# A change to a kernel

A Trainium2 kernel in raw Bass. Each change is traced through the code before it is run; then its result is given, and at the end why.

## The inputs

From the reference program:

~~~python
kernel_name = 'mk_decoder_preln_d2_seqx_r8_535db0'
~~~

The reference program's inputs, by name, type and shape:

~~~text
x: float32 [8, 128, 256]
ctx_2048: float32 [8, 128, 256]
L0_attn_W_down_kv: float32 [64, 256]
L0_attn_b_down_kv: float32 [64]
L0_attn_W_up_k: float32 [128, 64]
L0_attn_b_up_k: float32 [128]
L0_attn_W_up_v: float32 [128, 64]
L0_attn_b_up_v: float32 [128]
L0_attn_W_down_q: float32 [64, 256]
L0_attn_b_down_q: float32 [64]
L0_attn_W_up_q: float32 [128, 64]
L0_attn_b_up_q: float32 [128]
L0_attn_W_qr: float32 [1024, 64]
L0_attn_b_qr: float32 [1024]
L0_attn_W_kr: float32 [64, 256]
L0_attn_b_kr: float32 [64]
L0_attn_W_fc: float32 [256, 128]
L0_attn_b_fc: float32 [256]
L0_xattn_Wq: float32 [256, 256]
L0_xattn_Wk: float32 [256, 256]
L0_xattn_Wv: float32 [256, 256]
L0_ffn_factors: float32 [8, 256, 256]
L0_ffn_bias: float32 [256]
L1_attn_w_i: float32 [256, 256]
L1_attn_w_f: float32 [256, 256]
L1_attn_w_g: float32 [256, 256]
L1_attn_w_o: float32 [256, 256]
L1_attn_s_i: float32 [256]
L1_attn_s_f: float32 [256]
L1_attn_s_g: float32 [256]
L1_attn_s_o: float32 [256]
L1_attn_g_norm_w: float32 [256]
L1_xattn_Wq: float32 [256, 256]
L1_xattn_bq: float32 [256]
L1_xattn_Wkv: float32 [256, 512]
L1_xattn_bkv: float32 [512]
L1_xattn_Wp: float32 [256, 256]
L1_xattn_bp: float32 [256]
L1_ffn_w_router: float32 [64, 256]
L1_ffn_w_gate: float32 [64, 256, 192]
L1_ffn_w_up: float32 [64, 256, 192]
L1_ffn_w_down: float32 [64, 192, 256]
L1_ffn_w_sh_gate: float32 [256, 192]
L1_ffn_w_sh_up: float32 [256, 192]
L1_ffn_w_sh_down: float32 [192, 256]
~~~

## The kernel

This version passes the check below. Parts that the changes do not touch are left out, as marked.

~~~python
from contextlib import ExitStack
import concourse.bass as bass
from concourse import mybir
F32 = mybir.dt.float32
BF16 = mybir.dt.bfloat16
U16 = mybir.dt.uint16
U32 = mybir.dt.uint32
ALU = mybir.AluOpType
ACT = mybir.ActivationFunctionType
AX = mybir.AxisListType
P = 128
NT = 8
D = 256
KT = D // P
TOK = NT * P
# ... lines 16 to 18 left out
AH, ROPE, AC = 16, 64, 8
A_SCALE = 1.0 / (16 + 64) ** 0.5
BH, BD = 32, 8
EH, ED = 16, 16
NE, TOPK, CAP, HID = 64, 4, 32, 192
NG = NE // 4
PAIR = 2 * 2 * 2 * HID + 3 * D
W_COLS = {}
_at = 0
for _n, _w in [("dq", 128), ("dkv", 64), ("kr", 128), ("krs", 128), ("bq", 256), ("bkv", 512), ("wi", 256),
               ("wf", 256), ("wg", 256), ("wo", 256), ("eq", 256), ("ekv", 512), ("ep", 256), ("rt", 64),
               ("sgu", 384)]:
    W_COLS[_n] = (_at, _w)
    _at += _w
# ... lines 33 to 39 stand in the diff
B_ALL = _at
R_COLS = {}
_at = 0
for _n, _w in [("uv", 128), ("fc", 256), ("mix", 256), ("eq", 256), ("ek", 256), ("ep", 256)]:
    R_COLS[_n] = (_at, _w)
    _at += _w
# ... lines 46 to 52 stand in the diff
C_ALL = _at
def program(nc, x, ctx_in, w256, w64, wup, wfc, bcol, brow, cst, factors, experts, shdown, out):
    with ExitStack() as ctx:
        def sb(name, shape, dt=F32):
            return ctx.enter_context(nc.sbuf_tensor(name, shape, dt))
        sems = {}
        def S(name):
            if name not in sems:
                sems[name] = ctx.enter_context(nc.semaphore(name))
            return sems[name]
        xs = sb("xs", [P, NT, D])
        hrow = sb("hrow", [P, NT, D])
        hT = sb("hT", [P, KT, TOK])
# ... lines 66 to 79 left out
        def take(cols, dt=F32, shape=None, **kw):
            n = cols if dt == F32 else (cols + 1) // 2
            v = ar[:, place[0]:place[0] + n]
            place[0] += n
            assert place[0] <= ARENA, place[0]
            if dt != F32:
                v = v.bitcast(dt)
            return v.rearrange(shape, **kw) if shape else v
        ps = ctx.enter_context(nc.psum_tensor("ps", [P, 8 * BANK], F32))
        def bank(i, n=1):
            return ps[:, i * BANK:(i + n) * BANK]
        def w(name, kt, a=0, b=None):
            at, n = W_COLS[name]
            return W[:, kt, at + a:at + (n if b is None else b)]
        def bcol_(name, i=0):
            return bc[:, B_COLS[name][0] + i:B_COLS[name][0] + i + 1]
        def row(name):
            at, n = R_COLS[name]
            return br[:, at:at + n]
        def const(name):
            at, n = C_COLS[name]
            return cs[:, at:at + n]
# ... lines 102 to 118 stand in the diff
        a_o = take(128)
        a_kcr = a_p.rearrange("p b h n -> p (b h n)")[:, 0:TOK]
# ... lines 121 to 137 stand in the diff
        fac = take(8 * 512, shape="p (r n) -> p r n", r=8)
        b_e = b_raw.rearrange("p s t d -> p (s t d)").rearrange("p (u h n) -> p u h n", u=4, h=8)
        place[0] = 0
        d_f = take(KT * TOK, shape="p (k n) -> p k n", k=KT)
        d_n = take(KT * TOK, shape="p (k n) -> p k n", k=KT)
        d_i = take(KT * TOK, shape="p (k n) -> p k n", k=KT)
        d_g = take(KT * TOK, shape="p (k n) -> p k n", k=KT)
        d_u = take(KT * TOK, shape="p (k n) -> p k n", k=KT)
        d_h = take(KT * TOK, shape="p (k n) -> p k n", k=KT)
# ... lines 147 to 202 left out
        pw = sb("pw", [P, NG])
        tokr = sb("tokr", [P, NG])
        tokf = sb("tokf", [P, NG])
# ... lines 206 to 216 stand in the diff
            eng.wait_ge(S("E_uTP"), n + 1)
            if n >= 3:
                eng.wait_ge(S("E_oP"), n - 2)
            o, i = e_uT[:, n % 3, :, :].rearrange("p k n -> p (k n)"), bank(6).bitcast(U16)
            if on_scalar(n):
                eng.activation(o, i, ACT.Copy).then_inc(S("E_uT"), 1)
# ... lines 223 to 225 left out
        def _(sp):
            sp.dma_start(xs[:], x.rearrange("t p d -> p t d")).then_inc(S("x_in"), 16)
            sp.dma_start(ctxr, ctx_in.rearrange("t p d -> p t d")).then_inc(S("ctx_in"), 16)
            sp.dma_start(cs[:], cst).then_inc(S("cst_in"), 16)
            sp.dma_start(bc[:], bcol).then_inc(S("bc_in"), 16)
            n = W_COLS["bq"][0]
# ... lines 232 to 238 stand in the diff
            sp.dma_start(shd[:], shdown).then_inc(S("shd_in"), 16)
            sp.wait_ge(S("A_x"), NT)
            sp.dma_start(fac, factors).then_inc(S("fac_in"), 16)
            sp.wait_ge(S("E_k4T"), 8)
            sp.wait_ge(S("E_q4T"), NT)
            sp.wait_ge(S("E_v"), 2)
            for i in range(EARLY):
                sp.dma_start(slots[i], experts[i]).then_inc(S(f"slot{i // 2}"), 16)
            sp.wait_ge(S("ln_row"), NT * LNS)
            h_rows = h_dram.rearrange("(t p) d -> p t d", p=P)
            sp.dma_start(h_rows[:, :, 0:D], hrow[:]).then_inc(S("h_out"), 16)
            for i in range(EARLY, MID):
                sp.dma_start(slots[i], experts[i]).then_inc(S(f"slot{i // 2}"), 16)
            sp.wait_ge(S("F_wG"), 1)
            sp.dma_start(h_rows[:, :, D:D + NE], f_wG).then_inc(S("h_out"), 16)
            sp.wait_ge(S("F_tokP"), 1)
            for i in range(MID, SLOTS):
                sp.dma_start(slots[i], experts[i]).then_inc(S(f"slot{i // 2}"), 16)
            for g in range(NG):
                for i in range(SLOTS + 2 * g, min(SLOTS + 2 * g + 2, NE // 2)):
                    if i % 2 == 0:
                        sp.wait_ge(S("F_yP"), g + 1)
                    sp.dma_start(slots[i % SLOTS], experts[i]).then_inc(S(f"slot{i % SLOTS // 2}"), 16)
            for t in range(NT):
                sp.wait_ge(S("F_x"), t // 2 + 1)
                sp.dma_start(out[t], xs[:, t, :]).then_inc(S("out"), 16)
            sp.wait_ge(S("out"), 16 * NT)
        @block.gpsimd
        def _(pool):
# ... lines 268 to 300 stand in the diff
                    pool.wait_ge(S("C_fac"), r - 1)
                pool.tensor_tensor(fac[:, 0, :], fac[:, 0, :], fac[:, r, :], ALU.add).then_inc(S("C_fac"), 1)
            pool.wait_ge(S("D_x"), NT)
            pool.memset(e_k4[:, :, :, 3, :], 0.0).then_inc(S("E_0"), 1)
            pool.wait_ge(S("E_0"), 1)
            for s in range(2):
                if s:
                    pool.wait_ge(S("E_0"), 2)
                r = slice(64 * (1 - s), 64 * (1 - s) + 64)
# ... lines 310 to 326 left out
        def _(pe):
            def mm(o, l, r, start=True, stop=True, **kw):
                return pe.matmul(o, l, r, start=start, stop=stop, **kw)
# ... lines 330 to 337 left out
            def norm_columns(k):
                def wait(t):
                    pe.wait_ge(S("ln_row"), NT * k + t + 1)
                to_columns(hrow if k != ROUND else hrow, "ln_T", wait)
            pe.wait_ge(S("cst_in"), 16)
# ... lines 343 to 347 left out
            pe.wait_ge(S("hT"), 4)
            def columns(name, a, b, src, c, o, n=None):
                for k in range(KT):
                    i = mm(o, w(name, k, a, b), src[:, k, 512 * c:512 * c + 512], k == 0, k == KT - 1)
# ... lines 352 to 358 stand in the diff
                columns("kr", 0, 128, hT, c, bank(c), "A_krP")
                columns("krs", 0, 128, hT, c, bank(2 + c), "A_krP")
            pe.wait_ge(S("wA2_in"), 48)
            pe.wait_ge(S("A_cq"), 2)
            pe.wait_ge(S("A_ckv"), 2)
            for c in range(2):
                mm(bank(4 + c), wups[0:64, 0:128], a_cq[0:64, 512 * c:512 * c + 512]).then_inc(S("A_qcP"), 1)
            for c in range(2):
                mm(bank(6 + c), wups[0:64, 128:256], a_ckv[0:64, 512 * c:512 * c + 512]).then_inc(S("A_kcP"), 1)
            pe.wait_ge(S("A_kt"), 4)
            for t in range(NT):
                i = mm(bank(t // 4)[:, tok(t % 4)], a_ckv[0:64, tok(t)], wups[0:64, 256:384])
# ... lines 371 to 401 stand in the diff
                        pe.wait_ge(S("A_pT"), n - 1)
                    for j in range(4):
                        i = pe.transpose(bank(g % 2)[:, tok(j)], a_p[:, b % 2, 4 * g + j, :], ident)
                    i.then_inc(S("A_pTP"), 1)
            def a_values(b):
                if b > 0:
                    pe.wait_ge(S("A_oT"), b)
# ... lines 409 to 415 stand in the diff
                pe.wait_ge(S("A_oT"), b + 1)
                if b > 0:
                    pe.wait_ge(S("A_o2T"), b)
                for g in range(4):
                    i = pe.transpose(bank(3)[:, tok(g)], a_oT[:, tok(g)], ident)
                i.then_inc(S("A_o1P"), 1)
# ... lines 422 to 449 stand in the diff
                    pe.wait_ge(S("A_x"), t - 3)
                mm(bank(4 + t % 4)[:, 0:D], a_o2T[:, tok(t)], wfcs).then_inc(S("A_fc"), 1)
            norm_columns(1)
            pe.wait_ge(S("hT"), 8)
            pe.wait_ge(S("wB_in"), 16)
            for t in range(NT):
                if t >= 4:
                    pe.wait_ge(S("B_q"), t - 3)
                for k in range(KT):
                    i = mm(bank(4 + t % 4)[:, 0:D], hT[:, k, tok(t)], w("bq", k), k == 0, k == 1)
                i.then_inc(S("B_qP"), 1)
            for t in range(NT):
                pe.wait_ge(S("B_q"), t + 5 if t < 4 else 8)
                if t >= 4:
                    pe.wait_ge(S("B_k"), t - 3)
                    pe.wait_ge(S("B_ka"), t - 3)
                for k in range(KT):
                    i = mm(bank(4 + t % 4), ctxT[:, k, tok(t)], w("bkv", k), k == 0, k == 1)
                i.then_inc(S("B_kP"), 1)
            to_columns(b_raw[:, 1], "B_kTP", lambda t: pe.wait_ge(S("B_kn"), t + 1))
            pe.wait_ge(S("B_kT"), 4)
            to_columns(b_raw[:, 0], "B_qTP", lambda t: pe.wait_ge(S("B_qn"), t + 1))
# ... lines 472 to 486 stand in the diff
                m = n // 2
                pe.wait_ge(S("B_e"), n + 1)
                if u == 0 and m >= 2:
# ... lines 490 to 496 stand in the diff
                pe.wait_ge(S("B_oT"), m + 1)
                if m >= 2:
                    pe.wait_ge(S("B_o"), m - 1)
                for g in range(4):
                    i = pe.transpose(bank(6 + m % 2)[:, tok(g)], b_oT[:, m % 2, tok(g)], ident)
# ... lines 502 to 512 left out
            pe.wait_ge(S("hT"), 12)
# ... lines 514 to 521 left out
            pe.wait_ge(S("hT"), 16)
# ... lines 523 to 569 left out
            pe.wait_ge(S("hT"), 20)
# ... lines 571 to 645 left out
            pe.wait_ge(S("hT"), 24)
# ... lines 647 to 702 left out
            def experts_up(g):
# ... lines 704 to 707 left out
                for k in range(KT):
                    for e in range(4):
                        s = slots[(2 * g + e // 2) % SLOTS]
                        at = (e % 2) * 4 * HID + k * 2 * HID
                        i = mm(bank(g % 2)[32 * e:32 * e + 32, 0:2 * HID], xgT[:, g % 3, k, 32 * e:32 * e + 32],
                               s[:, at:at + 2 * HID], k == 0, k == 1, tile_position=(0, 32 * e),
                               skip_group_check=True)
                i.then_inc(S("F_upP"), 1)
            def experts_down(g):
# ... lines 717 to 723 left out
                for e in range(4):
                    s = slots[(2 * g + e // 2) % SLOTS]
                    at = 8 * HID + (e % 2) * D
                    mm(o[32 * e:32 * e + 32, 0:D], hgT[:, b, 0, 32 * e:32 * e + 32], s[:, at:at + D], True, False,
                       tile_position=(0, 32 * e), skip_group_check=True)
                for e in range(4):
                    s = slots[(2 * g + e // 2) % SLOTS]
                    r = slice(64 * (e % 2), 64 * (e % 2) + 64)
                    at = 8 * HID + 2 * D
                    i = mm(o[32 * e:32 * e + 32, 0:D], hgT[r, b, 1, 32 * e:32 * e + 32], s[r, at:at + D], False, True,
                           tile_position=(64 * (e % 2), 32 * e), skip_group_check=True)
                i.then_inc(S("F_yP"), 1)
            def to_tokens(g):
                pe.wait_ge(S("F_y"), g + 1)
                pe.wait_ge(S("F_to"), g + 1)
                for t in range(NT):
                    i = mm(to_stream(t), f_to[:, g % 3, tok(t)], yg[:, g % 2, :], False, g == NG - 1,
                           skip_group_check=True)
# ... lines 742 to 759 left out
        def _(act):
            def copy(o, i, n, scale=1.0):
                return act.activation(o, i, ACT.Copy, scale=scale).then_inc(S(n), 1)
            def norm_sd(k):
                act.wait_ge(S("ln_mv"), NT * (k + 1))
                act.activation(sd[:], mv[:, :, 1], ACT.Sqrt, bias=eps[:, 0:1]).then_inc(S("ln_sd"), 1)
            def norm_T(k):
                for n in (0, 2):
                    act.wait_ge(S("ln_T"), 4 * k + n + 1)
                    c = n // 2
                    copy(hT[:, 0, 512 * c:512 * c + 512], bank(n), "hT")
            act.wait_ge(S("eps"), 2)
            for n in (0, 2):
                act.wait_ge(S("ctx_P"), n + 1)
                copy(ctxT[:, 0, 512 * (n // 2):512 * (n // 2) + 512], bank(n), "ctxT")
            norm_sd(0)
            norm_T(0)
            act.wait_ge(S("bc_in"), 16)
# ... lines 778 to 785 stand in the diff
                               bias=bcol_("dkv")[0:64]).then_inc(S("A_ckv"), 1)
            for c in range(2):
# ... lines 788 to 793 stand in the diff
                    act.wait_ge(S("A_pTP"), 4 * (b - 2) + 2 * u + 2)
                for g in (2 * u, 2 * u + 1):
                    for j in range(4):
                        h = 4 * g + j
                        i = act.activation(a_p[:, b % 2, h, :], bank(4 + g)[:, tok(j)], ACT.Exp,
                                           bias=a_nm[:, b, h:h + 1])
                i.then_inc(S("A_p"), 1)
            def a_pT_copy(b, g):
                act.wait_ge(S("A_pTP"), 4 * b + g + 1)
# ... lines 803 to 821 stand in the diff
                act.wait_ge(S(ready), t + 1)
                n = NT * s + t
                act.activation(b_raw[:, s, t, :], bank(4 + t % 4)[:, 0:D], ACT.Copy)
# ... lines 825 to 827 left out
            for t in range(NT):
                b_part(0, t, "B_qP", "B_q")
            for t in range(NT):
                b_part(1, t, "B_kP", "B_ka")
# ... lines 832 to 842 stand in the diff
                    act.wait_ge(S("B_oP"), n - 3)
                u = n % 2
                act.activation(b_e[:, n % 4, :, :], bank(2 * u, 2).rearrange("p (h n) -> p h n", h=8), ACT.Exp,
                               scale=BD ** -0.5).then_inc(S("B_e"), 1)
# ... lines 847 to 858 left out
            for n in range(8, 12):
                k, c = (n - 8) // 2, n % 2
                act.wait_ge(S("D_P"), n + 1)
                act.activation(d_out(d_g, k, c), bank(4 + n % 4), ACT.Sigmoid,
                               scale=bcol_("sg", k)).then_inc(S("D_g"), 1)
            act.wait_ge(S("D_ms"), 1)
            act.activation(d_r[:, 1, :], d_r[:, 0, :], ACT.Sqrt, bias=eps[:, 0:1]).then_inc(S("D_sd"), 1)
            for n in range(4):
                k, c = n // 2, n % 2
                act.wait_ge(S("E_vP"), n + 1)
                act.activation(e_vf[:, k, 512 * c:512 * c + 512], bank(n), ACT.Identity,
                               bias=bcol_("ev", k)).then_inc(S("E_vf"), 1)
# ... lines 871 to 928 left out
        def _(dve):
# ... lines 930 to 934 left out
            def norm(k):
# ... lines 936 to 942 left out
                if k != ROUND:
                    for t in range(NT):
                        dve.tensor_scalar(hrow[:, t, :], xs[:, t, :], mv[:, t, 0:1], rs[:, t:t + 1], ALU.subtract,
                                          ALU.mult).then_inc(S("ln_row"), 1)
                else:
# ... lines 948 to 954 left out
                    for t in range(NT):
                        dve.tensor_scalar(hrow[:, t, :], hrow[:, t, :], MAGIC, 1.0 / 256, ALU.subtract,
                                          ALU.mult).then_inc(S("ln_row"), 1)
                for n in (1, 3):
                    dve.wait_ge(S("ln_T"), 4 * k + n + 1)
                    c = n // 2
                    dve.tensor_copy(hT[:, 1, 512 * c:512 * c + 512], bank(n)).then_inc(S("hT"), 1)
            dve.wait_ge(S("cst_in"), 16)
# ... lines 963 to 970 left out
            def table(name, n=4):
                return const(name).unsqueeze(1).to_broadcast([P, n, P])
            def rows4(v):
                return v.rearrange("p (b n) -> p b n", b=4)
            for c in range(2):
                dve.wait_ge(S("A_krP"), 2 * c + 2)
                dve.scalar_tensor_tensor(rows4(a_kst[:, 512 * c:512 * c + 512]), rows4(bank(c)), bcol_("kr"),
                                         table("kc"), ALU.add, ALU.mult).then_inc(S("A_kt"), 1)
                dve.scalar_tensor_tensor(rows4(a_t1[:, c, :]), rows4(bank(2 + c)), bcol_("krs"),
                                         table("ks"), ALU.add, ALU.mult).then_inc(S("A_kt"), 1)
            dve.wait_ge(S("A_kt"), 4)
# ... lines 982 to 1013 stand in the diff
                    dve.wait_ge(S("A_o1P"), b)
                dve.tensor_copy(a_oT, bank(2)).then_inc(S("A_oT"), 1)
            def a_out(b):
                dve.wait_ge(S("A_o1P"), b + 1)
                o = bank(3).rearrange("p (h d) -> p h d", d=32)
# ... lines 1019 to 1046 stand in the diff
                dve.tensor_reduce(b_ss[:, s, t * BH:(t + 1) * BH],
# ... lines 1048 to 1054 stand in the diff
            for s in (1, 0):
                for t in range(NT):
                    v = b_raw[:, s, t, :].rearrange("p (h d) -> p h d", d=BD)
# ... lines 1058 to 1068 stand in the diff
                    dve.wait_ge(S("B_o1P"), m - 1)
                dve.tensor_copy(b_oT[:, m % 2, :], bank(4 + m % 2)).then_inc(S("B_oT"), 1)
            def b_norm(m):
# ... lines 1072 to 1074 left out
                link(dve.reciprocal(b_rd[:, m % 2, :], o[:, :, BD]))
                dve.tensor_tensor(b_o[:, m % 2, :].rearrange("p (h d) -> p h d", d=BD), o[:, :, 0:BD],
                                  b_rd[:, m % 2, :].unsqueeze(2).to_broadcast([P, 16, BD]),
# ... lines 1078 to 1080 left out
                dve.tensor_tensor(v, v, b_o[:, m % 2, :], ALU.add).then_inc(S("B_x"), 1)
# ... lines 1082 to 1091 left out
            for t in range(NT):
                dve.wait_ge(S("C_P"), t + 1)
                dve.scalar_tensor_tensor(xs[:, t, :], bank(4 + t % 4)[:, 0:D], 8 ** -0.5, xs[:, t, :], ALU.mult,
                                         ALU.add).then_inc(S("C_x"), 1)
# ... lines 1096 to 1133 left out
            for t in range(NT):
# ... lines 1135 to 1138 left out
                dve.tensor_tensor(xs[:, t, :], xs[:, t, :], y, ALU.add).then_inc(S("D_x"), 1)
            def by_head(v):
                return v.rearrange("p (h d) -> p h d", d=ED)
            for t in range(NT):
                dve.wait_ge(S("E_kP"), t + 1)
                dve.tensor_tensor(e_kf[:, t * D:(t + 1) * D], bank(4 + t % 4)[:, 0:D], row("ek"),
                                  ALU.add).then_inc(S("E_kf"), 1)
# ... lines 1146 to 1179 left out
            for t in range(NT):
                dve.wait_ge(S("E_qP"), t + 1)
                q = e_qf[:, t % 2, :]
                dve.tensor_tensor(q, bank(4 + t % 2)[:, 0:D], row("eq"), ALU.add).then_inc(S("E_qf"), 1)
# ... lines 1184 to 1203 left out
            def e_max(n):
# ... lines 1205 to 1207 left out
                dve.tensor_scalar(e_bi[:, n:n + 1], e_nm[:, n:n + 1], e_sq[:, t, h:h + 1], LN255, ALU.mult,
                                  ALU.add).then_inc(S("E_bi"), 1)
# ... lines 1210 to 1225 left out
            for t in range(NT):
                dve.wait_ge(S("E_P"), t + 1)
                dve.tensor_tensor(xs[:, t, :], bank(2 + t % 2)[:, 0:D], xs[:, t, :], ALU.add).then_inc(S("E_x"), 1)
            dve.wait_ge(S("E_x"), NT)
            norm(5)
            dve.tensor_copy(f_utb, const("ut")).then_inc(S("F_cb"), 1)
# ... lines 1232 to 1244 left out
                i = dve.tensor_tensor(f_oh[:, t, :, :], const("iote").unsqueeze(1).to_broadcast([P, 4, NE]),
                                      ixf[:, t, 0:4].unsqueeze(2).to_broadcast([P, 4, NE]), ALU.is_equal)
            link(i)
            for t in range(NT):
                with nc.allow_low_precision("zeros and ones"):
                    dve.tensor_reduce(f_mask[:, t, :], f_oh[:, t, :, :].rearrange("p k e -> p e k"), AX.X,
                                      ALU.add).then_inc(S("F_mask"), 1)
# ... lines 1252 to 1289 left out
            def place_weights(g):
                dve.wait_ge(S(f"F_xg{g % 4}"), 16 * (g // 4 + 1))
                link(dve.tensor_tensor(f_pw[:, g % 2, :], xg[:, g % 4, D + 4 * g:D + 4 * g + 4], const("pm"), ALU.mult))
                dve.tensor_reduce(pw[:, g:g + 1], f_pw[:, g % 2, :], AX.X, ALU.add).then_inc(S("F_pw"), 1)
# ... lines 1294 to 1304 left out
            for b in range(NT // 2):
                dve.wait_ge(S("F_allP"), b + 1)
                v = xs[:, 2 * b:2 * b + 2, :].rearrange("p t d -> p (t d)")
                dve.tensor_tensor(v, v, bank(4 + b), ALU.add).then_inc(S("F_x"), 1)
def _tables():
    import numpy as np
    theta = (1.0 / 10000.0 ** (np.arange(0, ROPE, 2, dtype=np.float32) / np.float32(ROPE))).astype(np.float32)
    ang = np.arange(P, dtype=np.float32)[:, None] * theta[None, :]
    c = np.repeat(np.sin(ang), 2, axis=-1).T.astype(np.float32)
    s = np.repeat(np.cos(ang), 2, axis=-1).T.astype(np.float32)
    s[0::2] *= -1
    c, s = np.concatenate([c, c]), np.concatenate([s, s])
    k = np.float32(A_SCALE)
    mask = (np.arange(P)[:, None] // 8 % 4 == np.arange(4)[None, :]).astype(np.float32)
# ... lines 1319 to 1325 stand in the diff
    import concourse.bacc as bacc
    from concourse.bass_utils import run_bass_kernel_spmd
# ... lines 1328 to 1335 stand in the diff
    kr = a["L0_attn_W_kr"].T
    kvw = np.concatenate([a["L0_xattn_Wk"][0::2], a["L0_xattn_Wv"][0::2], a["L0_xattn_Wk"][1::2],
                          a["L0_xattn_Wv"][1::2]]).T
    w256 = np.concatenate([rows(m) for m in (
        np.concatenate([dq, dq], 1), a["L0_attn_W_down_kv"].T, np.concatenate([kr, kr], 1),
        np.concatenate([kr[:, swap], kr[:, swap]], 1), a["L0_xattn_Wq"].T, kvw, a["L1_attn_w_i"],
# ... lines 1342 to 1362 stand in the diff
                           a["L1_xattn_bkv"][:D], a["L1_xattn_bp"]])
    factors = a["L0_ffn_factors"].reshape(8, KT, P, D).transpose(2, 0, 1, 3).reshape(P, 8, KT * D)
    gu = np.concatenate([a["L1_ffn_w_gate"], a["L1_ffn_w_up"]], 2).reshape(NE // 2, 2, KT, P, 2 * HID)
    gu = gu.transpose(0, 3, 1, 2, 4).reshape(NE // 2, P, 8 * HID)
    dn = a["L1_ffn_w_down"].reshape(NE // 2, 2, HID, D)
    experts = np.concatenate([gu, dn[:, 0, :P], dn[:, 1, :P], dn[:, :, P:].reshape(NE // 2, P, D)], axis=2)
    shdown = np.zeros((P, 2, D), np.float32)
    shdown[:, 0] = a["L1_ffn_w_sh_down"][:P]
    shdown[0:HID - P, 1] = a["L1_ffn_w_sh_down"][P:]
    arrays = {"x": a["x"], "ctx": a["ctx_2048"], "w256": w256, "w64": w64, "wup": wup, "wfc": wfc, "bcol": bcol,
              "brow": brow, "cst": _tables(), "factors": factors, "experts": experts, "shdown": shdown}
    arrays = {f"in_{k}": np.ascontiguousarray(v) for k, v in arrays.items()}
# ... lines 1375 to 1380 left out
~~~

## The check

Each version is built for the chip and then run in the instruction-level simulator with its race detector on. The run must end, and the outputs must be finite and agree with the reference within bounds. A version can fail by a data race, a semaphore race, a deadlock, NaN or inf, wrong values, a read of memory that it has not written, or a refusal by the build. The simulator fills memory that was never written with NaN and refuses most reads of bytes that still belong to an earlier tile.

## Change 1, to the kernel above

~~~diff
--- before.py
+++ after.py
@@ -33,7 +33,7 @@
 W_ALL = _at
 B_COLS = {}
 _at = 0
-for _n, _w in [("dq", 1), ("dkv", 1), ("kr", 1), ("krs", 1), ("uq", 1), ("uk", 1), ("qr", 8), ("qrs", 8),
+for _n, _w in [("dq", 1), ("dkv", 1), ("kr", 1), ("krs", 1), ("uq", 1), ("uk", 1),
                ("ev", 2), ("si", 2), ("sf", 2), ("sg", 2), ("so", 2), ("gn", 2)]:
     B_COLS[_n] = (_at, _w)
     _at += _w
@@ -46,7 +46,7 @@
 R_ALL = _at
 C_COLS = {}
 _at = 0
-for _n, _w in [("id", 128), ("ut", 128), ("qc", 128), ("qs", 128), ("kc", 128), ("ks", 128), ("mask", 4),
+for _n, _w in [("id", 128), ("ut", 128), ("qt", 128), ("kc", 128), ("ks", 128), ("mask", 4),
                ("pm", 4), ("iote", 64), ("one", 1)]:
     C_COLS[_n] = (_at, _w)
     _at += _w
@@ -102,17 +102,19 @@
         ident = const("id")
         def tok(t, n=1):
             return slice(t * P, (t + n) * P)
+        def heads(v, n, d):
+            return v[:, :, 0:n * (d + 1)].rearrange("p t (h d) -> p t h d", h=n)
         place[0] = 0
         ctxr = take(NT * D, shape="p (t d) -> p t d", t=NT)
         place[0] = 0
         a_cq = take(TOK)
         a_ckv = take(TOK)
-        a_qc = take(TOK)
+        a_qc = take(4 * TOK, shape="p (g n) -> p g n", g=4)
         a_kst = take(TOK)
-        a_t1 = take(4 * 512, shape="p (b n) -> p b n", b=4)
-        a_q = take(8 * 512, shape="p (j n) -> p j n", j=8)
+        a_t1 = take(2 * 512, shape="p (b n) -> p b n", b=2)
+        a_q = take(2 * AH * 2 * P, shape="p (s h n) -> p s h n", s=2, h=AH)
         a_kc = take(4 * TOK, shape="p (j n) -> p j n", j=4)
-        a_v = take(NT * AH * 32, shape="p (b h d) -> p b h d", b=NT, h=AH)
+        a_v = take(NT * (AH * (AC + 1) + 32), shape="p (b n) -> p b n", b=NT)
         a_p = take(2 * 2048, shape="p (b h n) -> p b h n", b=2, h=AH)
         a_pT = take(4 * 512, shape="p (g n) -> p g n", g=4)
         a_oT = take(512)
@@ -121,17 +123,17 @@
         a_o2T = take(TOK)
         a_nm = take(NT * AH, shape="p (b h) -> p b h", b=NT)
         a_rd = take(AH)
-        w64s = take(1024)
+        w64s = take(2 * AH * ROPE)
         wups = take(384)
         wfcs = take(256)
         place[0] = 0
         b_raw = take(2 * NT * D, shape="p (s t d) -> p s t d", s=2, t=NT)
         b_sq = take(4 * D, shape="p (s d) -> p s d", s=4)
         b_ss = take(2 * NT * BH, shape="p (s n) -> p s n", s=2)
-        b_qT = take(KT * TOK, shape="p (k n) -> p k n", k=KT)
+        b_qM = take(4 * KT * TOK, shape="p (g k n) -> p g k n", g=4, k=KT)
         b_kT = take(KT * TOK, shape="p (k n) -> p k n", k=KT)
         b_kM = take(KT * 4 * TOK, shape="p (k j n) -> p k j n", k=KT, j=4)
-        b_v = take(NT * BH * 32, shape="p (t h d) -> p t h d", t=NT, h=BH)
+        b_v = take(NT * (BH * (BD + 1) + 32), shape="p (t n) -> p t n", t=NT)
         b_oT = take(2 * 512, shape="p (b n) -> p b n", b=2)
         b_rd = take(2 * 16, shape="p (b n) -> p b n", b=2)
         b_o = take(2 * P, shape="p (b n) -> p b n", b=2)
@@ -206,11 +208,11 @@
         toki = sb("toki", [P, NG], U32)
         shd = sb("shd", [P, 2, D])
         h_dram = nc.dram_tensor("h_dram", (TOK, D + NE), F32, kind="Internal").ap()
+        PIECES = NT // 2 * AH // 2
+        AHEAD = 12
         LNS = 6
         ROUND = 3
         block = ctx.enter_context(nc.Block())
-        def head_of(g, j):
-            return 2 * j + g % 2 + 8 * (g // 2)
         def on_scalar(n):
             return n % 2 == 1
         def e_turned(eng, n):
@@ -232,7 +234,7 @@
             sp.dma_start(W[:, :, 0:n], w256[:, :, 0:n]).then_inc(S("wA_in"), 16)
             sp.dma_start(br[:], brow.partition_broadcast(P)).then_inc(S("br_in"), 16)
             sp.wait_ge(S("ctxT"), 4)
-            sp.dma_start(w64s, w64).then_inc(S("wA2_in"), 16)
+            sp.dma_start(w64s[0:ROPE + 1, :], w64).then_inc(S("wA2_in"), 16)
             sp.dma_start(wups, wup).then_inc(S("wA2_in"), 16)
             sp.dma_start(wfcs, wfc).then_inc(S("wA2_in"), 16)
             sp.dma_start(W[:, :, n:W_ALL], w256[:, :, n:W_ALL]).then_inc(S("wB_in"), 16)
@@ -268,33 +270,22 @@
             pool.memset(eps[:, 0:1], 1e-5).then_inc(S("eps"), 1)
             pool.memset(eps[:, 1:2], 1e-6).then_inc(S("eps"), 1)
             pool.wait_ge(S("ctxT"), 4)
-            pool.memset(a_v, 0.0).then_inc(S("A_v0"), 1)
+            pool.memset(heads(a_v, AH, AC)[:, :, :, AC:AC + 1], 1.0).then_inc(S("A_v0"), 1)
             pool.wait_ge(S("A_v0"), 1)
-            pool.memset(a_v[:, :, :, AC:AC + 1], 1.0).then_inc(S("A_v0"), 1)
-            pool.wait_ge(S("A_kc"), 2)
-            pool.wait_ge(S("cst_in"), 16)
-            for j in range(4):
-                pool.tensor_scalar(a_kc[:, j, :], a_kcr, const("mask")[:, j:j + 1], None,
-                                   ALU.mult).then_inc(S("A_kM"), 1)
-            for n in range(16):
-                c, j = n // 8, n % 8
-                pool.wait_ge(S("A_t"), 2 * (n + 1))
-                if c == 1:
-                    pool.wait_ge(S("A_S"), 2 * 4)
-                b = (n % 2) * 2
-                pool.tensor_tensor(a_q[:, j, :], a_t1[:, b, :], a_t1[:, b + 1, :], ALU.add).then_inc(S("A_q"), 1)
+            pool.memset(a_cq[ROPE:ROPE + 1, :], 1.0).then_inc(S("A_v0"), 1)
+            pool.wait_ge(S("A_v0"), 2)
+            pool.memset(a_v[:, :, AH * (AC + 1):], 0.0).then_inc(S("A_v0"), 1)
+            pool.wait_ge(S("A_v0"), 3)
+            pool.memset(a_qc, 0.0).then_inc(S("A_v0"), 1)
             pool.wait_ge(S("br_in"), 16)
             for t in range(NT):
                 pool.tensor_tensor(xs[:, t, :], xs[:, t, :], row("fc"), ALU.add).then_inc(S("A_xb"), 1)
             pool.wait_ge(S("A_x"), NT)
-            pool.memset(b_v, 0.0).then_inc(S("B_v0"), 1)
+            pool.memset(b_qM, 0.0).then_inc(S("B_v0"), 1)
             pool.wait_ge(S("B_v0"), 1)
-            pool.memset(b_v[:, :, :, BD:BD + 1], 1.0).then_inc(S("B_v0"), 1)
-            pool.wait_ge(S("B_kT"), 4)
-            for k in range(KT):
-                for j in range(4):
-                    pool.tensor_scalar(b_kM[:, k, j, :], b_kT[:, k, :], const("mask")[:, j:j + 1], None,
-                                       ALU.mult).then_inc(S("B_kM"), 1)
+            pool.memset(heads(b_v, BH, BD)[:, :, :, BD:BD + 1], 1.0).then_inc(S("B_v0"), 1)
+            pool.wait_ge(S("B_v0"), 2)
+            pool.memset(b_v[:, :, BH * (BD + 1):], 0.0).then_inc(S("B_v0"), 1)
             pool.wait_ge(S("fac_in"), 16)
             for r in range(1, 8):
                 if r > 1:
@@ -352,7 +343,7 @@
                 if n:
                     i.then_inc(S(n), 1)
             for c in range(2):
-                columns("dq", 0, 128, hT, c, bank(4 + c), "A_cqP")
+                columns("dq", 0, 64, hT, c, bank(4 + c)[0:64], "A_cqP")
             for c in range(2):
                 columns("dkv", 0, 64, hT, c, bank(6 + c)[0:64], "A_ckvP")
             for c in range(2):
@@ -371,31 +362,25 @@
                 if t % 4 == 3:
                     i.then_inc(S("A_vP"), 1)
             pe.wait_ge(S("A_v"), 2)
-            def rotated(c):
-                for j in range(8):
-                    n = 8 * c + j
-                    b = 2 * (n % 2)
-                    if n >= 2:
-                        pe.wait_ge(S("A_t"), 2 * (n - 1))
-                    mm(bank(b), w64s[0:64, tok(j)], a_cq[0:64, 512 * c:512 * c + 512]).then_inc(S("A_qP"), 1)
-                    mm(bank(b + 1), w64s[64:128, tok(j)], a_cq[64:128, 512 * c:512 * c + 512],
-                       tile_position=(64, 0)).then_inc(S("A_qP"), 1)
+            def rotated(p):
+                for i in range(2):
+                    h = 2 * (p % 8) + i
+                    m = mm(bank(p % 2)[:, 256 * i:256 * i + 256], w64s[0:ROPE + 1, tok(h)],
+                           a_cq[0:ROPE + 1, 256 * (p // 8):256 * (p // 8) + 256])
+                m.then_inc(S("A_qP"), 1)
             def a_scores(b, u):
                 if b > 0:
                     pe.wait_ge(S("A_p"), 2 * (b - 1) + u + 1)
+                pe.wait_ge(S("A_q"), 8 * (b // 2 + 1))
                 for g in (2 * u, 2 * u + 1):
-                    r = slice(32 * g, 32 * g + 32)
-                    mm(bank(4 + g), a_qc[r, tok(b)], a_kc[r, :, tok(b)], True, False, skip_group_check=True,
-                       tile_position=(32 * g, 0))
-                for j in range(4):
-                    for g in (2 * u, 2 * u + 1):
-                        h = head_of(g, j)
-                        r = slice(64 * (h % 2), 64 * (h % 2) + 64)
-                        i = mm(bank(4 + g)[:, tok(j)], a_q[r, h // 2, tok(b % 4)], a_kst[r, tok(b)], False, j == 3,
-                               skip_group_check=True, tile_position=(64 * (h % 2), 0))
+                    mm(bank(4 + g), a_qc[:, g, tok(b)], a_kc[:, :, tok(b)], True, False, skip_group_check=True)
+                    for j in range(4):
+                        i = mm(bank(4 + g)[:, tok(j)], a_q[:, b // 2 % 2, 4 * g + j, tok(b % 2)], a_kst[:, tok(b)],
+                               False, j == 3, skip_group_check=True)
                 i.then_inc(S("A_S"), 1)
             def a_turn(b, u):
                 pe.wait_ge(S("A_p"), 2 * b + u + 1)
+                pe.wait_ge(S("A_q"), min(PIECES, AHEAD + 4 * b + 2 * u))
                 for g in (2 * u, 2 * u + 1):
                     n = 4 * b + g
                     if n >= 2:
@@ -409,7 +394,7 @@
                 for g in range(4):
                     pe.wait_ge(S("A_pT"), 4 * b + g + 1)
                     for j in range(4):
-                        i = mm(bank(2)[32 * j:32 * j + 32, tok(g)], a_v[:, b, head_of(g, j), :],
+                        i = mm(bank(2)[32 * j:32 * j + 32, tok(g)], a_v[:, b, (AC + 1) * (4 * g + j):(AC + 1) * (4 * g + j) + 32],
                                a_pT[:, g, tok(j)], tile_position=(0, 32 * j))
                 i.then_inc(S("A_oP"), 1)
             def a_out1(b):
@@ -422,28 +407,31 @@
             def a_out2(b):
                 pe.wait_ge(S("A_o"), b + 1)
                 pe.transpose(bank(3)[:, 0:P], a_o, ident).then_inc(S("A_o2P"), 1)
-            for half in range(2):
-                if half == 1:
-                    pe.wait_ge(S("A_o2T"), 4)
-                    pe.wait_ge(S("A_pT"), 16)
-                rotated(half)
-                if half == 0:
-                    pe.wait_ge(S("A_qc"), 2)
-                    pe.wait_ge(S("A_kM"), 4)
-                    pe.wait_ge(S("A_k"), 2)
-                pe.wait_ge(S("A_q"), 8 * (half + 1))
+            pe.wait_ge(S("A_v0"), 4)
+            for p in range(AHEAD):
+                if p >= 2:
+                    pe.wait_ge(S("A_q"), p - 1)
+                rotated(p)
+            pe.wait_ge(S("A_qc"), 2)
+            pe.wait_ge(S("A_kM"), 4)
+            pe.wait_ge(S("A_k"), 2)
+            for u in range(2):
+                a_scores(0, u)
+            for b in range(NT):
                 for u in range(2):
-                    a_scores(4 * half, u)
-                for b in range(4 * half, 4 * half + 4):
-                    for u in range(2):
-                        a_turn(b, u)
-                        if b % 4 > 0:
-                            (a_out1, a_out2)[u](b - 1)
-                        if b % 4 < 3:
-                            a_scores(b + 1, u)
-                    a_values(b)
-                a_out1(b)
-                a_out2(b)
+                    a_turn(b, u)
+                    if b + 1 < NT:
+                        a_scores(b + 1, u)
+                    for i in range(2):
+                        p = AHEAD + 4 * b + 2 * u + i
+                        if p < PIECES:
+                            pe.wait_ge(S("A_pT"), 4 * b + 2 * u + i + 1)
+                            rotated(p)
+                    if b > 0:
+                        (a_out1, a_out2)[u](b - 1)
+                a_values(b)
+            a_out1(NT - 1)
+            a_out2(NT - 1)
             pe.wait_ge(S("A_o2T"), NT)
             for t in range(NT):
                 if t >= 4:
@@ -472,15 +460,14 @@
             pe.wait_ge(S("B_qT"), 4)
             pe.wait_ge(S("B_kM"), 8)
             pe.wait_ge(S("B_k"), NT)
+            pe.wait_ge(S("B_v0"), 3)
             def b_scores(n):
                 t, f, u = n // 4, n // 2 % 2, n % 2
                 if n >= 2:
                     pe.wait_ge(S("B_e"), n - 1)
                 for j in range(4):
                     for g in (2 * u, 2 * u + 1):
-                        r = slice(32 * g, 32 * g + 32)
-                        i = mm(bank(g)[:, tok(j)], b_kM[r, f, j, tok(t)], b_qT[r, f, tok(t)],
-                               tile_position=(32 * g, 0))
+                        i = mm(bank(g)[:, tok(j)], b_kM[:, f, j, tok(t)], b_qM[:, g, f, tok(t)])
                 i.then_inc(S("B_S"), 1)
             def b_values(n):
                 t, f, u = n // 4, n // 2 % 2, n % 2
@@ -490,7 +477,8 @@
                     pe.wait_ge(S("B_oT"), m - 1)
                 for g in (2 * u, 2 * u + 1):
                     for j in range(4):
-                        i = mm(bank(4 + m % 2)[32 * j:32 * j + 32, tok(g)], b_v[:, t, 16 * f + 4 * g + j, :],
+                        at = (BD + 1) * (16 * f + 4 * g + j)
+                        i = mm(bank(4 + m % 2)[32 * j:32 * j + 32, tok(g)], b_v[:, t, at:at + 32],
                                b_e[:, n % 4, 4 * (g % 2) + j, :], tile_position=(0, 32 * j))
                 i.then_inc(S("B_oP"), 1)
             def b_out(m):
@@ -778,8 +766,8 @@
             act.wait_ge(S("ctxT"), 4)
             for c in range(2):
                 act.wait_ge(S("A_cqP"), c + 1)
-                act.activation(a_cq[:, 512 * c:512 * c + 512], bank(4 + c), ACT.Identity,
-                               bias=bcol_("dq")).then_inc(S("A_cq"), 1)
+                act.activation(a_cq[0:64, 512 * c:512 * c + 512], bank(4 + c)[0:64], ACT.Identity,
+                               bias=bcol_("dq")[0:64]).then_inc(S("A_cq"), 1)
             for c in range(2):
                 act.wait_ge(S("A_ckvP"), c + 1)
                 act.activation(a_ckv[0:64, 512 * c:512 * c + 512], bank(6 + c)[0:64], ACT.Identity,
@@ -788,6 +776,9 @@
                 act.wait_ge(S("A_kcP"), c + 1)
                 act.activation(a_kcr[:, 512 * c:512 * c + 512], bank(6 + c), ACT.Identity,
                                bias=bcol_("uk")).then_inc(S("A_kc"), 1)
+            act.wait_ge(S("A_kc"), 2)
+            for j in range(4):
+                copy(a_kc[:, j, :], a_kcr, "A_kM", const("mask")[:, j:j + 1])
             def a_exp(b, u):
                 act.wait_ge(S("A_nm"), 2 * b + u + 1)
                 if b >= 2:
@@ -803,19 +794,14 @@
                 if b > 0:
                     act.wait_ge(S("A_oP"), b)
                 copy(a_pT[:, g, :], bank(g % 2), "A_pT")
+            for u in range(2):
+                a_exp(0, u)
             for b in range(NT):
-                a_exp(b, 0)
-                if b % 4:
-                    a_pT_copy(b - 1, 2)
-                    a_pT_copy(b - 1, 3)
-                    a_exp(b, 1)
-                else:
-                    a_exp(b, 1)
-                a_pT_copy(b, 0)
-                a_pT_copy(b, 1)
-                if b % 4 == 3:
-                    a_pT_copy(b, 2)
-                    a_pT_copy(b, 3)
+                for u in range(2):
+                    a_pT_copy(b, 2 * u)
+                    a_pT_copy(b, 2 * u + 1)
+                    if b + 1 < NT:
+                        a_exp(b + 1, u)
             norm_sd(1)
             norm_T(1)
             def b_part(s, t, ready, done):
@@ -832,11 +818,19 @@
             act.wait_ge(S("B_ss"), 2 * NT)
             act.activation(b_ss[:, :, :], b_ss[:, :, :], ACT.Sqrt, bias=eps[:, 1:2],
                            scale=1.0 / BD).then_inc(S("B_sd"), 1)
-            for name in ("B_k", "B_q"):
-                for n in (0, 2):
-                    act.wait_ge(S(name + "TP"), n + 1)
-                    dst = b_kT if name == "B_k" else b_qT
-                    copy(dst[:, 0, 512 * (n // 2):512 * (n // 2) + 512], bank(n), name + "T")
+            for n in (0, 2):
+                act.wait_ge(S("B_kTP"), n + 1)
+                copy(b_kT[:, 0, 512 * (n // 2):512 * (n // 2) + 512], bank(n), "B_kT")
+            act.wait_ge(S("B_kT"), 2)
+            for j in range(4):
+                copy(b_kM[:, 0, j, :], b_kT[:, 0, :], "B_kM", const("mask")[:, j:j + 1])
+            act.wait_ge(S("B_v0"), 1)
+            for n in (0, 2):
+                act.wait_ge(S("B_qTP"), n + 1)
+                for g in range(4):
+                    r = slice(32 * g, 32 * g + 32)
+                    i = act.activation(b_qM[r, g, 0, 512 * (n // 2):512 * (n // 2) + 512], bank(n)[r], ACT.Copy)
+                i.then_inc(S("B_qT"), 1)
             for n in range(4 * NT):
                 act.wait_ge(S("B_S"), n + 1)
                 if n >= 4:
@@ -982,32 +976,28 @@
             for c in range(2):
                 k = a_kst[:, 512 * c:512 * c + 512]
                 dve.tensor_tensor(k, k, a_t1[:, c, :], ALU.add).then_inc(S("A_k"), 1)
+            dve.wait_ge(S("A_v0"), 4)
             for c in range(2):
                 dve.wait_ge(S("A_qcP"), c + 1)
-                dve.tensor_scalar(a_qc[:, 512 * c:512 * c + 512], bank(4 + c), bcol_("uq"), A_SCALE, ALU.add,
-                                  ALU.mult).then_inc(S("A_qc"), 1)
-            dve.wait_ge(S("A_v0"), 2)
+                for g in range(4):
+                    r = slice(32 * g, 32 * g + 32)
+                    i = dve.tensor_scalar(a_qc[r, g, 512 * c:512 * c + 512], bank(4 + c)[r], bcol_("uq")[r], A_SCALE,
+                                          ALU.add, ALU.mult)
+                i.then_inc(S("A_qc"), 1)
             dve.wait_ge(S("br_in"), 16)
             for c in range(2):
                 dve.wait_ge(S("A_vP"), c + 1)
                 for b in range(4):
-                    i = dve.tensor_tensor(a_v[:, 4 * c + b, :, 0:AC],
+                    i = dve.tensor_tensor(heads(a_v, AH, AC)[:, 4 * c + b, :, 0:AC],
                                           bank(c)[:, tok(b)].rearrange("p (h d) -> p h d", h=AH),
                                           row("uv").rearrange("p (h d) -> p h d", h=AH), ALU.add)
                 i.then_inc(S("A_v"), 1)
-            def a_rot(c):
-                for j in range(8):
-                    n = 8 * c + j
-                    b = 2 * (n % 2)
-                    dve.wait_ge(S("A_qP"), 2 * n + 2)
-                    if n >= 2:
-                        dve.wait_ge(S("A_q"), n - 1)
-                    elif n == 0:
-                        dve.wait_ge(S("A_k"), 2)
-                    dve.scalar_tensor_tensor(rows4(a_t1[:, b, :]), rows4(bank(b)), bcol_("qr", j), table("qc"),
-                                             ALU.add, ALU.mult).then_inc(S("A_t"), 1)
-                    dve.scalar_tensor_tensor(rows4(a_t1[:, b + 1, :]), rows4(bank(b + 1)), bcol_("qrs", j),
-                                             table("qs"), ALU.add, ALU.mult).then_inc(S("A_t"), 1)
+            def a_rot(p):
+                dve.wait_ge(S("A_qP"), p + 1)
+                if p // 8 >= 2:
+                    dve.wait_ge(S("A_S"), 4 * (p // 8 - 1))
+                v = a_q[:, p // 8 % 2, 2 * (p % 8):2 * (p % 8) + 2, :].rearrange("p h n -> p (h n)")
+                dve.tensor_tensor(rows4(v), rows4(bank(p % 2)), table("qt"), ALU.mult).then_inc(S("A_q"), 1)
             def a_out_T(b):
                 dve.wait_ge(S("A_oP"), b + 1)
                 if b > 0:
@@ -1019,28 +1009,34 @@
                 link(dve.reciprocal(a_rd, o[:, :, AC]))
                 dve.tensor_tensor(a_o.rearrange("p (h d) -> p h d", d=AC), o[:, :, 0:AC],
                                   a_rd.unsqueeze(2).to_broadcast([P, AH, AC]), ALU.mult).then_inc(S("A_o"), 1)
+            def a_o2(b):
                 dve.wait_ge(S("A_o2P"), b + 1)
                 dve.tensor_copy(a_o2T[:, tok(b)], bank(3)[:, 0:P]).then_inc(S("A_o2T"), 1)
+            def a_max(b, u):
+                dve.wait_ge(S("A_S"), 2 * b + u + 1)
+                dve.tensor_reduce(a_nm[:, b, 8 * u:8 * u + 8], bank(4 + 2 * u, 2).rearrange("p (h n) -> p h n", h=8),
+                                  AX.X, ALU.max, negate=True).then_inc(S("A_nm"), 1)
+            for p in range(AHEAD):
+                a_rot(p)
+            for u in range(2):
+                a_max(0, u)
             for b in range(NT):
-                if b % 4 == 0:
-                    a_rot(b // 4)
                 for u in range(2):
-                    dve.wait_ge(S("A_S"), 2 * b + u + 1)
-                    dve.tensor_reduce(a_nm[:, b, 8 * u:8 * u + 8],
-                                      bank(4 + 2 * u, 2).rearrange("p (h n) -> p h n", h=8), AX.X, ALU.max,
-                                      negate=True).then_inc(S("A_nm"), 1)
-                    if b % 4:
-                        (a_out_T, a_out)[u](b - 1)
-                if b % 4 == 3:
-                    a_out_T(b)
-                    a_out(b)
+                    if b + 1 < NT:
+                        a_max(b + 1, u)
+                    for p in range(AHEAD + 4 * b + 2 * u, min(AHEAD + 4 * b + 2 * u + 2, PIECES)):
+                        a_rot(p)
+                    if b > 0:
+                        (a_out, a_o2)[u](b - 1)
+                a_out_T(b)
+            a_out(NT - 1)
+            a_o2(NT - 1)
             for t in range(NT):
                 dve.wait_ge(S("A_fc"), t + 1)
                 dve.wait_ge(S("A_xb"), t + 1)
                 dve.tensor_tensor(xs[:, t, :], bank(4 + t % 4)[:, 0:D], xs[:, t, :], ALU.add).then_inc(S("A_x"), 1)
             dve.wait_ge(S("A_x"), NT)
             norm(1)
-            dve.wait_ge(S("B_v0"), 2)
             for n in range(2 * NT):
                 s, t = n // NT, n % NT
                 dve.wait_ge(S("B_ka" if s else "B_q"), t + 1)
@@ -1048,7 +1044,7 @@
                                   b_sq[:, n % 4, :].rearrange("p (h d) -> p h d", d=BD), AX.X,
                                   ALU.add).then_inc(S("B_ss"), 1)
                 if s:
-                    dve.tensor_copy(b_v[:, t, :, 0:BD], bank(4 + t % 4)[:, D:2 * D].rearrange(
+                    dve.tensor_copy(heads(b_v, BH, BD)[:, t, :, 0:BD], bank(4 + t % 4)[:, D:2 * D].rearrange(
                         "p (h d) -> p h d", d=BD)).then_inc(S("B_k"), 1)
             dve.wait_ge(S("B_sd"), 1)
             link(dve.reciprocal(b_ss[:, :, :], b_ss[:, :, :]))
@@ -1058,11 +1054,22 @@
                     r = b_ss[:, s, t * BH:(t + 1) * BH].unsqueeze(2).to_broadcast([P, BH, BD])
                     dve.tensor_tensor(v, v, r, ALU.mult).then_inc(S("B_kn" if s else "B_qn"), 1)
                 for n in (1, 3):
-                    name = "B_k" if s else "B_q"
-                    dve.wait_ge(S(name + "TP"), n + 1)
-                    dst = b_kT if s else b_qT
-                    dve.tensor_copy(dst[:, 1, 512 * (n // 2):512 * (n // 2) + 512], bank(n)).then_inc(
-                        S(name + "T"), 1)
+                    v = slice(512 * (n // 2), 512 * (n // 2) + 512)
+                    if s:
+                        dve.wait_ge(S("B_kTP"), n + 1)
+                        i = dve.tensor_copy(b_kT[:, 1, v], bank(n)).then_inc(S("B_kT"), 1)
+                    else:
+                        dve.wait_ge(S("B_qTP"), n + 1)
+                        for g in range(4):
+                            r = slice(32 * g, 32 * g + 32)
+                            i = dve.tensor_copy(b_qM[r, g, 1, v], bank(n)[r])
+                        i.then_inc(S("B_qT"), 1)
+                if s:
+                    dve.wait_ge(S("B_kT"), 4)
+                    for j in range(4):
+                        dve.tensor_scalar(b_kM[:, 1, j, :], b_kT[:, 1, :], const("mask")[:, j:j + 1], None,
+                                          ALU.mult).then_inc(S("B_kM"), 1)
+                    dve.wait_ge(S("B_v0"), 1)
             def b_turn(m):
                 dve.wait_ge(S("B_oP"), 2 * m + 2)
                 if m >= 2:
@@ -1319,7 +1326,7 @@
     pm = (np.arange(P)[:, None] // CAP == np.arange(4)[None, :]).astype(np.float32)
     iote = np.broadcast_to(np.arange(NE, dtype=np.float32), (P, NE))
     return np.ascontiguousarray(np.concatenate(
-        [np.eye(P, dtype=np.float32), np.triu(np.ones((P, P), np.float32)), c * k, s * k, c, s, mask, pm, iote,
+        [np.eye(P, dtype=np.float32), np.triu(np.ones((P, P), np.float32)), np.concatenate([c[:ROPE], s[:ROPE]]) * k, c, s, mask, pm, iote,
          np.ones((P, 1), np.float32)], axis=1))
 def kernel(**inputs):
     import numpy as np
@@ -1328,8 +1335,6 @@
     a = {k: np.asarray(v) for k, v in inputs.items()}
     def rows(m):
         return m.reshape(KT, P, -1).transpose(1, 0, 2)
-    order = [2 * j + g % 2 + 8 * (g // 2) for g in range(4) for j in range(4)]
-    feat = np.array([h * AC + d for h in order for d in range(AC)])
     swap = np.arange(ROPE) ^ 1
     swap_all = np.arange(AH * ROPE) ^ 1
     dq = a["L0_attn_W_down_q"].T
@@ -1342,21 +1347,22 @@
         a["L1_attn_w_f"], a["L1_attn_w_g"], a["L1_attn_w_o"].T, a["L1_xattn_Wq"], a["L1_xattn_Wkv"],
         a["L1_xattn_Wp"], a["L1_ffn_w_router"].T,
         np.concatenate([a["L1_ffn_w_sh_gate"], a["L1_ffn_w_sh_up"]], 1))], axis=2)
-    qr = a["L0_attn_W_qr"]
-    w64 = np.concatenate([qr.T, qr[swap_all].T])
+    qr, bqr = a["L0_attn_W_qr"], a["L0_attn_b_qr"]
+    both = np.concatenate([qr.reshape(AH, ROPE, -1), qr[swap_all].reshape(AH, ROPE, -1)], 1).reshape(2 * AH * ROPE, -1)
+    b_both = np.concatenate([bqr.reshape(AH, ROPE), bqr[swap_all].reshape(AH, ROPE)], 1).reshape(1, -1)
+    w64 = np.concatenate([both.T, b_both])
     wup = np.zeros((P, 384), np.float32)
-    wup[0:64] = np.concatenate([a["L0_attn_W_up_q"][feat].T, a["L0_attn_W_up_k"][feat].T,
+    wup[0:64] = np.concatenate([a["L0_attn_W_up_q"].T, a["L0_attn_W_up_k"].T,
                                 a["L0_attn_W_up_v"].T], 1)
-    wfc = a["L0_attn_W_fc"].T[feat]
+    wfc = a["L0_attn_W_fc"].T
     def column(v, n=1):
         return v.reshape(n, -1).T
     pad = np.zeros(64, np.float32)
-    bq, bkr, bqr = a["L0_attn_b_down_q"], a["L0_attn_b_kr"], a["L0_attn_b_qr"]
+    bq, bkr = a["L0_attn_b_down_q"], a["L0_attn_b_kr"]
     bcol = np.concatenate([
         column(np.concatenate([bq, bq])), column(np.concatenate([a["L0_attn_b_down_kv"], pad])),
         column(np.concatenate([bkr, bkr])), column(np.concatenate([bkr[swap], bkr[swap]])),
-        column(a["L0_attn_b_up_q"][feat]), column(a["L0_attn_b_up_k"][feat]), column(bqr, 8),
-        column(bqr[swap_all], 8), column(a["L1_xattn_bkv"][D:], 2), column(a["L1_attn_s_i"], 2),
+        column(a["L0_attn_b_up_q"]), column(a["L0_attn_b_up_k"]), column(a["L1_xattn_bkv"][D:], 2), column(a["L1_attn_s_i"], 2),
         column(a["L1_attn_s_f"], 2), column(a["L1_attn_s_g"], 2), column(a["L1_attn_s_o"], 2),
         column(a["L1_attn_g_norm_w"], 2)], axis=1)
     brow = np.concatenate([a["L0_attn_b_up_v"], a["L0_attn_b_fc"], a["L0_ffn_bias"], a["L1_xattn_bq"],
~~~

### Trace

1. The diff, in order.
- B_COLS loses `qr`/`qrs`. C_COLS swaps `qc`,`qs` for `qt`.
- Arena: `a_qc` 4×1024, `a_t1` 2×512, `a_q` [2,16,256], packed `a_v`, `w64s` 2048, `b_qM` for `b_qT`, packed `b_v`.
- `PIECES`, `AHEAD` added. `w64` lands in 65 rows.
- Pool: new memsets on `A_v0` (4) and `B_v0` (3). Masking and rotary sums leave Pool.
- PE: `dq` 64 wide, `rotated(p)` in banks 0/1, full-height scores, packed `a_values`, one pipeline over b, `b_scores`/`b_values` re-indexed.
- ACT: `a_cq[0:64]`, `a_kc` masks, new exp/copy order, `B_kT` wait, `b_kM[:,0]`, `b_qM[:,:,0]`.
- DVE: `a_qc` by quadrant, `a_rot` on `A_q`, `a_o2`, `a_max`, `b_kM[:,1]`, `b_qM[:,:,1]`.
- Host: tables, `w64`, feature order.

2. Space. Phase A ends at column 32528 (28048 before). Phase B with `fac` is 27936+4096 = 32032 (31520 before). `ARENA` stands in left-out lines, so the total cannot be formed. The assert in `take` remains an unseen bound.

3. Is row 64 of `a_cq` written before the bias matmul reads it? Pool writes `a_cq[ROPE:ROPE+1, :]` under `A_v0`, after `ctxT` 4 has freed `ctxr`. PE waits `A_v0` 4 before `rotated(0)`, and `A_cq` 2 earlier. ACT writes only rows 0:64. Rows 0:65 of `w64s` come by DMA under `wA2_in` 48. Closed.

4. Do the rotary values agree? `w64` holds 64 straight and 64 swapped columns per head. `qt` has c in rows 0:64 and s in rows 64:128, both scaled. `a_kst` repeats the rotated key in both halves, so a 128-row contraction gives the sum. Piece p fills heads 2(p%8), 2(p%8)+1 for blocks 2(p//8), +1: `256 * (p // 8)` runs 0, 256, 512, 768. `rows4` covers 4×128. The values fit.

5. Can `a_q` be overwritten early, or the pipeline block? Pieces 0..11 come first. `a_scores(0,u)` needs `A_q` 8. At b=0 pieces 12..15 follow, so `a_scores(2,0)` at b=1 finds its 16. Piece 16 reuses slot 0 after `A_S` 4, both units of blocks 0 and 1, and `a_scores(1,1)` was issued at b=0. Piece 24 needs `A_S` 8, and `a_scores(3,1)` was issued at b=2. At b=3 `a_scores(4,0)` needs 24, and 12+12 pieces exist. At b=4 pieces 28..31 finish, and `a_scores(6,0)` at b=5 needs 32. No cycle.

6. Banks 0/1 are shared by pieces and transposes. `a_turn(b,u)` waits `A_q` 12+4b+2u, capped at 32, so earlier pieces are out. Piece 12 writes bank 0 after `A_pT` 1, the copy of g=0; piece 13 writes bank 1 after `A_pT` 2. The middle case b=3,u=0 takes p=24 after `A_pT` 13. In bank 3, `a_out1(b-1)` waits `A_o2T` b-1 and `a_out2(b-1)` waits `A_o` b. Closed.

7. Scores. The first matmul covers 512 columns with start True, and the later ones accumulate; the Trainium skill (PSUM page) says bits are cleared for the whole bank, then added where set. `a_qc` is zeroed by Pool (`A_v0` 4 precedes the DVE writes) and filled per quadrant. Masks j choose 8 rows per quadrant, giving head 4g+j. The unpermuted `wfc` and `a_rd` order match.

8. Packed values. Head 15 reads columns 135..166 of 176. Columns 144..175 are zeroed, ones sit at 8 of each 9, DVE fills 0..7. In B, head 31 reads 279..310 of 320. PE waits `A_v0` 4 and `B_v0` 3. Spill rows past the ninth are finite and unused.

9. `a_kcr` lies inside `a_p`. ACT waits `A_kc` 2, which only ACT raises, then makes the masks. `a_exp(0,0)` needs `A_nm`, hence `A_S`, hence PE's `A_kM` 4, so the overwrite follows the mask reads.

10. B queries. `b_qM` is zeroed under `B_v0` 1, which ACT and DVE each await before their quadrant writes. `B_qT` reaches 4 as two ACT plus two DVE increments. `B_kM` reaches 8 as four plus four. PE waits for both totals. `b_v` no longer has a full memset, so DVE's columns 0:8 are disjoint from Pool's column 8 and pad.

11. What does the new ACT wait on `B_kT` guarantee? ACT issues `copy(b_kT[:, 0, 512 * (n // 2):512 * (n // 2) + 512], bank(n), "B_kT")` for n=0 and 2, then `act.wait_ge(S("B_kT"), 2)`, then reads all of `b_kT[:, 0, :]`. DVE also raises the semaphore: `i = dve.tensor_copy(b_kT[:, 1, v], bank(n)).then_inc(S("B_kT"), 1)` for n=1 and 3.

12. Values by hand: ACT n=0 gives 1. DVE n=1, released by `B_kTP` 2, can give 2. ACT n=2, released by `B_kTP` 3, may still be writing columns 512:1024. The wait of 2 is then already met by one ACT and one DVE increment, and the mask copy for j=0 may read those columns.

13. Does anything order DVE n=1 after ACT n=2? DVE waits only for `B_kTP` and its own `B_kn` work. ACT waits nothing from DVE between its copies. Does one queue close it? The Trainium skill (VectorE page) reports a stale same-engine read-after-write without a semaphore, a ScalarE accumulator used as the next scale included. This kernel also guards such a pair with `A_kc`. The old Pool wait was for 4, the full total, and DVE's own new wait is 4. ACT's 2 is a partial total of two unordered producers, so it stays open.

14. Remaining places: `a_kc` and `b_kM[:,0]` take a [P,1] scale; the ScalarE interface permits that. `hT`, `ctxT`, `B_qT` and `B_kM` are awaited at full totals in the printed lines.

15. Weighing. The count of `B_kT` is mixed on every schedule, and the read after it is unprotected. The forecast is a semaphore race at ACT's wait for 2, met before the value error or data race that it can produce. The unseen `ARENA` bound and any slack in the detector are the lesser doubts.

Verdict before the run: it fails with a semaphore race (chance of passing: 9 in 100).

### Result

The version failed with a data race.

~~~text
RaceCondition: Single-core race (core 0)
WRITE(xs) without proper synchronization with prior op READ(xs) which is DVE instruction #4, but this WRITE is only synchronized with DVE instructions through #3.
Prior Instruction I-7399 : DVE BNStats wait:S[x_in]>=16 out=[dt.float32@st_set:[[48, 128], [1, 6]]] in=[dt.float32@xs_set:[[2048, 128], [1, 256]]] 
Current Instruction I-147 :  PL TensorTensor wait:S[br_in]>=16 out=[dt.float32@xs_set:[[2048, 128], [1, 256]]] in=[dt.float32@xs_set:[[2048, 128], [1, 256]], dt.float32@br_set+128:[[1408, 128], [1, 256]]] op=AluOpType.add  update:S[A_xb]++1
~~~

## Trying a fix

The message: Pool's I-147, the add of `row("fc")` into `xs`, writes while DVE instruction #4, a BNStats reading `xs` after `x_in` 16, is unordered before it; Pool is synchronized with DVE only through #3. Change 1 removed Pool's sixteen rotary sums, whose `A_t` waits had carried the order. The remaining waits, `ctxT`, `A_v0` and `br_in`, say nothing of the first norm, whose statistics and `hrow` writes both read `xs`. A repair must hold Pool until those reads end. `ln_row` at `NT` counts the last of them, and only DVE raises it. Separately, steps 11 to 13 rightly found that ACT's `B_kT` 2 mixes two producers; it must ask for the full total 4.

~~~diff
--- before.py
+++ after.py
@@ -279,4 +279,5 @@
             pool.memset(a_qc, 0.0).then_inc(S("A_v0"), 1)
             pool.wait_ge(S("br_in"), 16)
+            pool.wait_ge(S("ln_row"), NT)
             for t in range(NT):
                 pool.tensor_tensor(xs[:, t, :], xs[:, t, :], row("fc"), ALU.add).then_inc(S("A_xb"), 1)
@@ -822,5 +823,5 @@
                 act.wait_ge(S("B_kTP"), n + 1)
                 copy(b_kT[:, 0, 512 * (n // 2):512 * (n // 2) + 512], bank(n), "B_kT")
-            act.wait_ge(S("B_kT"), 2)
+            act.wait_ge(S("B_kT"), 4)
             for j in range(4):
                 copy(b_kM[:, 0, j, :], b_kT[:, 0, :], "B_kM", const("mask")[:, j:j + 1])
~~~

Norm 0 ends its `xs` reads at `ln_row` 8, and norm 1 cannot raise it before `A_x`, which needs Pool's `A_xb`, so the count is exact. The memsets DVE awaits stand earlier, so no cycle forms. `B_kT` 4 needs only steps independent of ACT's masks. The main risk is another hidden fault, such as Pool's and DVE's interleaved, unordered writes of `b_v`, or a left-out dependence; passing is likelier than not. Chance of passing: 77 in 100.

The patched version passed the check.

The run confirms that the two waits suffice for the check; it was not made on a chip, and it tested neither hunk alone. The `ln_row` wait cures the reported race. It asks for more than the order needs: tile t's add needs only `ln_row` at `t + 1`, a wait that could stand inside the loop. The statistics of the norm stand in left-out lines; the message shows one of them reading `xs`, and that they all end before the `hrow` writes is inferred from what those writes use. `B_kT` 4 also holds ACT's k=0 masks for DVE's k=1 copies; a semaphore of ACT's own would spare that.

## Why change 1 failed

The deciding rule comes from the message and from the Trainium skill's architecture page: engines run independently, and unsynchronised access to the same memory is a real hazard.

Before the change, the last `A_t` wait asked for 32, and the old `a_rot` raised it behind `norm(0)` in DVE's queue. The removed `A_kc` 2 also stood behind it, through `A_kcP` and PE's `hT` 4. A chip could normalise `x` plus bias; not run.

The trace in hindsight. Step 1 wrote "Masking and rotary sums leave Pool", but no later step listed the waits in the removed block or asked what stood behind them. The untouched lines after it, `pool.wait_ge(S("br_in"), 16)` and the add into `xs`, were never visited. It was silently assumed that the add was still late enough. Listing the readers of `xs`, the printed `dve.tensor_scalar(hrow[:, t, :], xs[:, t, :], ...)` among them, against `ctxT`, `A_v0` and `br_in` would have shown that none covers `norm(0)`.

Steps 11 to 13 rightly found that `act.wait_ge(S("B_kT"), 2)` can be met by one ACT and one DVE increment. The first run stopped earlier, and no run shows what that wait would have produced. Step 15 forecast a semaphore race at that wait as the first fault to be met. That was false: the run reported the data race on `xs`, which the trace had missed.

The column totals of step 2 and the piece counts of steps 5 and 6 recount correctly.

To carry over. When a change moves work off an engine, list every wait in the removed block and check which later accesses of that engine, unchanged ones included, relied on it, here an in-place add into a buffer that another engine still reads.
